# A change to a kernel

A Trainium2 kernel in Tile. Each change is traced through the code before it is run; then its result is given, and at the end why.

## The inputs

From the reference program:

~~~python
kernel_name = 'mk_conv_attn_hybrid_d2_conv_nhwc256_ae8ea6'
~~~

The reference program's inputs, by name, type and shape:

~~~text
x: float32 [4, 32, 96, 256]
L0_conv_t_in_w: float32 [1024, 256]
L0_conv_t_conv_w: float32 [512, 4]
L0_conv_t_conv_b: float32 [512]
L0_conv_t_xproj_w: float32 [48, 512]
L0_conv_t_dt_w: float32 [512, 16]
L0_conv_t_dt_b: float32 [512]
L0_conv_t_A_log: float32 [512, 16]
L0_conv_t_D: float32 [512]
L0_conv_t_out_w: float32 [256, 512]
L0_conv_d_in_w: float32 [1024, 256]
L0_conv_d_conv_w: float32 [512, 4]
L0_conv_d_conv_b: float32 [512]
L0_conv_d_xproj_w: float32 [48, 512]
L0_conv_d_dt_w: float32 [512, 16]
L0_conv_d_dt_b: float32 [512]
L0_conv_d_A_log: float32 [512, 16]
L0_conv_d_D: float32 [512]
L0_conv_d_out_w: float32 [256, 512]
L1_attn_Wt: float32 [256, 32]
L1_attn_Wx: float32 [256, 32]
L1_attn_bh: float32 [32]
L1_attn_Wa: float32 [32, 1]
L1_attn_ba: float32 [1]
L1_ffn_W_gat: float32 [256, 16]
L1_ffn_att_src: float32 [4, 4]
L1_ffn_att_dst: float32 [4, 4]
L1_ffn_b_gat: float32 [16]
L1_ffn_ln_gamma: float32 [16]
L1_ffn_ln_beta: float32 [16]
L1_ffn_W1: float32 [4, 256, 512]
L1_ffn_b1: float32 [4, 512]
L1_ffn_W2: float32 [4, 512, 256]
L1_ffn_b2: float32 [4, 256]
L1_ffn_edge_index: int32 [2, 1048576]
~~~

## The kernel

This version passes the check below. Parts that the changes do not touch are left out, as marked.

~~~python
from contextlib import ExitStack
from itertools import chain
import concourse.bass as bass
import concourse.tile as tile
from concourse import bass_isa, mybir
from concourse._compat import with_exitstack
F32 = mybir.dt.float32
I32 = mybir.dt.int32
U16 = mybir.dt.uint16
BF16 = mybir.dt.bfloat16
AF = mybir.ActivationFunctionType
ALU = mybir.AluOpType
AX = mybir.AxisListType
PSUM = bass.MemoryType.PSUM
P = 128
B, NV, S, C = 4, 32, 96, 256
TOK = NV * S
M = B * TOK
NT = TOK // P
KC = C // P
DI, DS, DR, DCONV = 512, 16, 16, 4
EC = DI // P
GN_G = 32
T = 384
# ... lines 25 to 31 stand in the diff
NQT = P // QU
KQ = TOK // NQT
# ... lines 34 to 40 stand in the diff
HF = HEADS * NEXP
NE = 1048576
EW = NE // P
E1, G1 = 128, 16
EU, EG = 32, 2
NH = M // P
VALID = 1 << 14
ROW = HEADS + HF
class Layer0:
    def __init__(self, ctx, tc, ident, a, x1):
        self.nc = nc = tc.nc
# ... lines 52 to 63 stand in the diff
        nc, wk, ps, const = self.nc, self.wk, self.ps, self.const
        gavg = const.tile([P, P], F32, tag="gavg", name="gavg")
        nc.sync.dma_start(gavg, self.a["gavg"])
        eps = const.tile([P, 1], F32, tag="eps", name="eps")
        nc.vector.memset(eps, 1e-5)
        self.gm = const.tile([P, KC, B], F32, tag="gm", name="gm")
        self.gr = const.tile([P, KC, B], F32, tag="gr", name="gr")
        HB = TOK // 2
        NB = HB // 512
        for b in range(B):
            gm = self.gm[:, :, b]
            mv = wk.tile([P, KC, 2], F32, tag="gmv", name="gmv")
            gv = wk.tile([P, KC], F32, tag="gv", name="gv")
# ... lines 77 to 83 stand in the diff
                nc.vector.bn_aggr(mv[:, k, :], stats.rearrange("p i n s -> p (i n s)"))
            pg = ps.tile([P, T], F32, tag="pp", name="pg")
            nc.tensor.matmul(pg[:, :KC], gavg, mv[:, :, 0], start=True, stop=True)
            nc.vector.tensor_copy(gm, pg[:, :KC])
            nc.vector.tensor_tensor(gv, mv[:, :, 0], gm, ALU.subtract)
            nc.vector.tensor_tensor(gv, gv, gv, ALU.mult)
            nc.vector.tensor_tensor(gv, gv, mv[:, :, 1], ALU.add)
            pg2 = ps.tile([P, T], F32, tag="pp", name="pg2")
# ... lines 92 to 289 stand in the diff
        self.ident, self.x1, self.x2, self.xn2T = ident, x1, x2, xn2T
        self.tab_s, self.tab_a = tab_s, tab_a
        pool = lambda name, bufs, **k: ctx.enter_context(tc.tile_pool(name=name, bufs=bufs, **k))
        const = self.const = pool("atc", 1)
        self.rows, self.th, self.wk = pool("atr", 2), pool("atb", TH_BUFS), pool("atw", 1)
        self.ps_e = pool("ate", PE_BUFS, space=PSUM)
        self.ps_v = pool("atv", PV_BUFS, space=PSUM)
        def load(name, shape, ap):
            t = const.tile(shape, F32, tag=name, name=name)
            nc.sync.dma_start(t, ap)
            return t
        self.wt = load("wt_rep", [P, KC, P], a["wt_rep"].rearrange("(k p) m -> p k m", p=P))
        self.wx = load("wx_rep", [P, KC, P], a["wx_rep"].rearrange("(k p) m -> p k m", p=P))
        self.bh = load("bh_rep", [P, 1], a["bh_rep"])
# ... lines 304 to 310 left out
        self.sel = const.tile([P, QU], F32, tag="sel", name="sel")
        nc.vector.tensor_tensor(self.sel, ident[:, :QU], ident[:, QU:2 * QU], ALU.add)
        for q in range(2, P // QU):
            nc.vector.tensor_tensor(self.sel, self.sel, ident[:, q * QU:(q + 1) * QU], ALU.add)
        self.state = [{} for _ in range(B)]
# ... lines 316 to 322 stand in the diff
    def inverse_roots(self, mv):
        rs = self.rows.tile([P, NT], F32, tag="lrs", name="lrs")
        self.nc.scalar.activation(rs, mv[:, :, 1], AF.Sqrt, bias=self.eps)
        self.nc.vector.reciprocal(rs, rs)
        return rs
    def normalized(self, to, of, mv, rs, n):
        self.nc.vector.tensor_scalar(to, of, mv[:, n, 0:1], rs[:, n:n + 1], ALU.subtract, ALU.mult)
    def statistics(self, mv, n, row):
        st = self.wk.tile([P, 6], F32, tag="lst", name="lst", bufs=2)
        self.nc.vector.bn_stats(st, row)
        self.nc.vector.bn_aggr(mv[:, n, :], st)
    def transposed(self, rows):
        t = self.wk.tile([P, KC, CT * P], F32, tag="xTc", name="xTc")
        pt = self.psum("pt")
        for k in range(KC):
            for i in range(CT):
                c0 = (k * CT + i) * P
                self.nc.tensor.transpose(pt[:, c0:c0 + P], rows[:, i, k * P:(k + 1) * P], self.ident)
        self.nc.vector.tensor_copy(t.rearrange("p k x -> p (k x)"), pt)
        return t
    def keys(self, b):
# ... lines 344 to 420 stand in the diff
        t, u = n // NU, n % NU
        if u == 0:
            s["mx"] = self.wk.tile([P, NU], F32, tag="mx", name="mx", bufs=3)
            s["pvs"] = self.wk.tile([P, NU, C + 1], F32, tag="pvs", name="pvs")
        mx, pvs = s["mx"], s["pvs"]
        nb = self.wk.tile([P, 1], F32, tag="nb", name="nb", bufs=2)
        pes = pe[:, :, :KQ // 2]
        nc.vector.tensor_reduce(mx[:, u:u + 1], pes, AX.XY, ALU.max)
        nc.vector.tensor_tensor(mx[:, u:u + 1], mx[:, u:u + 1], self.ba, ALU.add)
        nc.vector.tensor_tensor(nb, self.ba, mx[:, u:u + 1], ALU.subtract)
        pr = self.wk.tile([P, KQ], F32, tag="pr", name="pr")
        nc.scalar.activation(pr.rearrange("p (j x) -> p j x", j=2), pes, AF.Exp, bias=nb,
                             accum_out=pvs[:, u, C:])
        NK = KQ // P
        pT = self.wk.tile([P, NK, P], F32, tag="pT", name="pT")
        def turn(i0, i1):
            pt = self.psum("ptw")
            for i in range(i0, i1):
                nc.tensor.transpose(pt[:, (i - i0) * P:(i - i0 + 1) * P], pr[:, i * P:(i + 1) * P],
                                    self.ident)
            nc.vector.tensor_copy(pT[:, i0:i1, :].rearrange("p i x -> p (i x)"),
                                  pt[:, :(i1 - i0) * P])
        def values():
            pv = self.psum("pv")
            for i in range(NK):
# ... lines 446 to 455 stand in the diff
        NU = P // QU
        f = self.wk.tile([P, NU], F32, tag="f", name="f", bufs=2)
        x = self.wk.tile([P, C], F32, tag="x", name="x", bufs=2)
        row0 = b * TOK + t * P
        src = self.x1[b].rearrange("v s c -> (v s) c")[t * P:(t + 1) * P, :]
        def factors():
# ... lines 462 to 470 left out
        def factors2():
# ... lines 472 to 476 left out
        def together():
            sf = self.wk.tile([P, NU, QU], F32, tag="sf", name="sf")
            po = self.psum("po")
            for u in range(NU):
# ... lines 481 to 503 stand in the diff
                    nc.tensor.matmul(ph[:, i * HF:(i + 1) * HF], xT[:, k, i * P:(i + 1) * P],
                                     self.wg[:, k, :], start=(k == 0), stop=(k == KC - 1))
            hb = self.wk.tile([P, CT, ROW], F32, tag="hb", name="hb")
            db = self.wk.tile([P, CT, HEADS], F32, tag="db", name="db")
            nc.vector.tensor_copy(hb[:, :, HEADS:],
                                  ph[:, :CT * HF].rearrange("p (n f) -> p n f", f=HF))
            tmp = self.wk.tile([P, CT, HF], F32, tag="gtmp", name="gtmp")
            for rep, dst in ((self.asr, hb), (self.adr, db)):
                nc.vector.tensor_tensor(tmp, hb[:, :, HEADS:],
                                        rep.unsqueeze(1).to_broadcast([P, CT, HF]), ALU.mult)
                nc.vector.tensor_reduce(dst[:, :, 0:HEADS],
                                        tmp.rearrange("p n (h x) -> p n h x", x=NEXP),
# ... lines 516 to 553 stand in the diff
    move = p.tile([P, EW], U16, tag="move", name="move")
    count = p.tile([P, 1], F32, tag="count", name="count")
    nc.vector.tensor_scalar(bit, keep, -1.0, 1.0, ALU.mult, ALU.add)
    nc.vector.tensor_tensor_scan(move, bit, bit, 0.0, ALU.add, ALU.max)
# ... lines 558 to 568 left out
def steps_of(nc, p, count, name):
    most = p.tile([P, 1], F32, tag=f"m_{name}", name=f"m_{name}")
    steps = p.tile([P, 1], I32, tag=f"s_{name}", name=f"s_{name}")
# ... lines 572 to 574 left out
def graph_gates(tc, a, tab_s, tab_a, tab_d, gates):
    nc = tc.nc
    with ExitStack() as ctx:
        const = ctx.enter_context(tc.tile_pool(name="gc", bufs=1))
        def load(name, n):
            t = const.tile([P, n], F32, tag=name, name=name)
            nc.sync.dma_start(t, a[name])
            return t
# ... lines 583 to 604 left out
        acc = const.tile([P, NH, ROW], F32, tag="acc", name="acc")
# ... lines 606 to 629 left out
        with ExitStack() as ectx:
# ... lines 631 to 634 left out
            with tc.tile_pool(name="ge", bufs=2) as p:
# ... lines 636 to 647 left out
            with tc.tile_pool(name="g1", bufs=3) as p, \
                    tc.tile_pool(name="g1p", bufs=1, space=PSUM) as ps:
# ... lines 650 to 711 left out
        with tc.tile_pool(name="gf", bufs=1) as p:
# ... lines 713 to 767 left out
def experts(tc, a, x2, xn2T, gates, out):
    nc = tc.nc
    FC = FF // P
    TB = 512
    NQ = TB // P
    with ExitStack() as ctx:
        const = ctx.enter_context(tc.tile_pool(name="fc", bufs=1))
        io = ctx.enter_context(tc.tile_pool(name="fi", bufs=2))
        hp = ctx.enter_context(tc.tile_pool(name="fh", bufs=2))
        ps_h = ctx.enter_context(tc.tile_pool(name="fp", bufs=4, space=PSUM))
        ps_o = ctx.enter_context(tc.tile_pool(name="fo", bufs=4, space=PSUM))
# ... lines 779 to 794 left out
                h = hp.tile([P, FC, TB], F32, tag="h1", name="h1")
# ... lines 796 to 802 left out
                    po = ps_o.tile([P, TB], F32, tag="po", name="po3")
# ... lines 804 to 815 left out
    dram = ctx.enter_context(tc.tile_pool(name="dram", bufs=1, space=bass.MemoryType.DRAM))
    x1 = [dram.tile([NV, S, C], F32, tag=f"x1_{b}", name=f"x1_{b}") for b in range(B)]
    x2 = dram.tile([M, C], F32, tag="x2", name="x2")
# ... lines 819 to 823 left out
    ident = keep.tile([P, P], F32, tag="ident", name="ident")
# ... lines 825 to 884 left out
~~~

## The check

Each version is built for the chip and then run in the instruction-level simulator with its race detector on. The run must end, and the outputs must be finite and agree with the reference within bounds. A version can fail by a data race, a semaphore race, a deadlock, NaN or inf, wrong values, a read of memory that it has not written, or a refusal by the build. The simulator fills memory that was never written with NaN and refuses most reads of bytes that still belong to an earlier tile. Tile gives a tile its slot at its first write; tiles of one tag take their slots in the order in which the code first writes them, while other ready work may be reordered; a deadlock over slots is found when the kernel is built. The race detector takes semaphore waits and drains, with what follows from them, as order. Queue order serves between TensorE's matmuls and transposes, except in the row-tile case below; on another engine it does not order a compute instruction's write after an earlier compute instruction's read, whatever the distance. It also counts as data races, when nothing orders them, two engines on one PSUM bank and 32-partition quadrant, reads included; two matmuls from different row tiles of one tiling mode into one bank and quadrant; and two Pool instructions in which different Q7 cores both read or both write the same 16 partitions, the cores being counted from each operand's start partition. A wait on an engine's compute instruction covers its earlier compute instructions. Most reads of SBUF or PSUM bytes last written under another tensor's name are refused, padding included.

## Change 1, to the kernel above

~~~diff
--- before.py
+++ after.py
@@ -25,7 +25,7 @@
 NF = DR + 2 * DS
 SG = 4
 SB = 2
-PP_BUFS, PY_BUFS, DA_BUFS = 1, 1, 3
+DA_BUFS = 3
 U_ATT = 32
 R_ATT = P // U_ATT
 QU = 32
@@ -34,7 +34,6 @@
 LAG = 2
 CT = 2
 TH_BUFS, PE_BUFS, PV_BUFS = 3, 1, 1
-SPREAD = 0.95
 JB = 512
 NJ = TOK // JB
 HEADS, NEXP, FF = 4, 4, 512
@@ -52,12 +51,12 @@
         self.ident, self.a, self.x1 = ident, a, x1
         pool = lambda name, bufs, **k: ctx.enter_context(tc.tile_pool(name=name, bufs=bufs, **k))
         self.const, self.wk, self.st = pool("l0c", 1), pool("l0w", 1), pool("l0s", 2)
-        self.ps, self.ps_y = pool("l0p", PP_BUFS, space=PSUM), pool("l0y", PY_BUFS, space=PSUM)
+        self.ps, self.ps_u = pool("l0p", 1, space=PSUM), pool("l0u", 1, space=PSUM)
         self.dram = pool("l0d", 1, space=bass.MemoryType.DRAM)
         ps_a = pool("l0a", 1, space=PSUM)
         self.dA = [ps_a.tile([P, 512], F32, tag=f"dA{i}", name=f"dA{i}") for i in range(DA_BUFS)]
         self.turn = 0
-        self.xt = [self.dram.tile([KC, P, NV, S], F32, tag="xt", name="xt", bufs=2)
+        self.xt = [self.dram.tile([KC, P, NV, S], F32, tag="xt", name="xt", bufs=3)
                    for _ in range(B)]
         self.group_norm()
     def group_norm(self):
@@ -77,7 +76,7 @@
             for k in range(KC):
                 stats = wk.tile([P, 2, NB, 6], F32, tag="gst", name="gst")
                 for i in range(2):
-                    xs = self.st.tile([P, HB], F32, tag="h", name="xs")
+                    xs = wk.tile([P, HB], F32, tag="dt", name="xs", bufs=2)
                     nc.sync.dma_start(xs, self.a["xT"][k * P:(k + 1) * P, b, i * HB:(i + 1) * HB])
                     for j in range(NB):
                         nc.vector.bn_stats(stats[:, i, j, :], xs[:, j * 512:(j + 1) * 512])
@@ -92,198 +91,365 @@
             nc.tensor.matmul(pg2[:, :KC], gavg, gv, start=True, stop=True)
             nc.scalar.activation(self.gr[:, :, b], pg2[:, :KC], AF.Sqrt, bias=eps)
         nc.vector.reciprocal(self.gr, self.gr)
-    def weights(self, w, name, keys, bufs=1):
-        nc, t = self.nc, {}
-        def load(key, shape, ap, bufs=bufs):
-            if key in keys:
-                t[key] = self.const.tile(shape, F32, tag=f"w_{key}", name=f"{name}_{key}", bufs=bufs)
-                nc.sync.dma_start(t[key], ap)
+    def weights(self, way, keys, bufs=1):
+        nc, t, w = self.nc, {}, self.a[way]
         w_in = w["in_wT"].rearrange("(k p) e -> p k e", p=P)
-        load("in_x", [P, KC, DI], w_in[:, :, :DI])
-        load("in_z", [P, KC, DI], w_in[:, :, DI:])
-        load("conv", [P, EC, DCONV], w["conv_w"].rearrange("(c p) k -> p c k", p=P))
-        load("convb", [P, EC], w["conv_b"])
-        load("xproj", [P, EC, NF], w["xproj_wT"].rearrange("(c p) f -> p c f", p=P))
-        load("dt", [DR, DI], w["dt_wT"])
-        load("dtb", [P, EC], w["dt_b"])
-        load("A", [P, EC, DS], w["A_log"].rearrange("(c p) s -> p c s", p=P))
-        load("D", [P, EC], w["D"])
-        load("out", [P, EC, C], w["out_wT"].rearrange("(c p) d -> p c d", p=P))
-        if "A" in keys:
-            nc.scalar.activation(t["A"], t["A"], AF.Exp)
-            nc.vector.tensor_scalar(t["A"], t["A"], -1.0, None, ALU.mult)
-        for key in ("xproj", "D", "out"):
-            if key in keys:
-                nc.vector.tensor_scalar(t[key], t[key], 0.5, None, ALU.mult)
-        if "xproj" in keys:
-            b = t["xproj"][:, :, DR:DR + DS]
-            nc.vector.tensor_scalar(b, b, 0.5, None, ALU.mult)
+        aps = {
+            "in_x": ([P, KC, DI], w_in[:, :, :DI]),
+            "in_z": ([P, KC, DI], w_in[:, :, DI:]),
+            "conv": ([P, EC, DCONV], w["conv_w"].rearrange("(c p) k -> p c k", p=P)),
+            "convb": ([P, EC], w["conv_b"]),
+            "xproj": ([P, EC, NF], w["xproj_wT"].rearrange("(c p) f -> p c f", p=P)),
+            "dt": ([DR, DI], w["dt_wT"]),
+            "dtb": ([P, EC], w["dt_b"]),
+            "A": ([P, EC, DS], w["A_log"].rearrange("(c p) s -> p c s", p=P)),
+            "D": ([P, EC], w["D"]),
+            "out": ([P, EC, C], w["out_wT"].rearrange("(c p) d -> p c d", p=P)),
+        }
+        for key in keys:
+            shape, ap = aps[key]
+            t[key] = self.const.tile(shape, F32, tag=f"w_{key}", name=f"{way}_{key}", bufs=bufs)
+            nc.sync.dma_start(t[key], ap)
         return t
-    def front(self, b, way, i, blk):
+    def scale_front(self, t):
+        nc, x = self.nc, t["xproj"]
+        nc.vector.tensor_scalar(x, x, 0.5, None, ALU.mult)
+        nc.vector.tensor_scalar(x[:, :, DR:DR + DS], x[:, :, DR:DR + DS], 0.5, None, ALU.mult)
+    def scale_states(self, t):
+        nc = self.nc
+        nc.scalar.activation(t["A"], t["A"], AF.Exp)
+        nc.vector.tensor_scalar(t["A"], t["A"], -1.0, None, ALU.mult)
+        nc.vector.tensor_scalar(t["D"], t["D"], 0.5, None, ALU.mult)
+    def front(self, blk):
         nc, wk, ps = self.nc, self.wk, self.ps
-        L, ns = (S, T // NV) if way == "t" else (NV, T // NV)
-        blk.update(b=b, way=way, i=i, L=L)
-        if i == 0:
-            self.wf = self.weights(self.a[way], way, ("in_x", "conv", "convb", "xproj", "dt", "dtb"))
-        w = self.wf
-        xin = wk.tile([P, KC, T], F32, tag="xin", name="xin", bufs=2)
+        b, way, i, L = blk["b"], blk["way"], blk["i"], blk["L"]
+        ns = T // NV
+        jobs = {}
+        def at(slot):
+            return lambda f: jobs.setdefault(slot, []).append(f)
+        v = {}
+        @at(0 if way == "t" else 9)
+        def _():
+            v["xin"] = xin = wk.tile([P, KC, T], F32, tag="xin", name="xin", bufs=2)
+            for k in range(KC):
+                if way == "t":
+                    nc.sync.dma_start(xin[:, k, :],
+                                      self.a["xT"][k * P:(k + 1) * P, b, i * T:(i + 1) * T])
+                else:
+                    nc.sync.dma_start(xin[:, k, :].rearrange("p (v s) -> p v s", s=ns),
+                                      self.xt[b][k, :, :, i * ns:(i + 1) * ns])
+            if way == "t":
+                blk["x"] = lambda k: xin[:, k, :]
+            else:
+                blk["x"] = lambda k: xin[:, k, :].rearrange("p (v s) -> p s v", s=ns)
+            blk["xc"] = [None] * EC
         if way == "t":
-            for k in range(KC):
-                nc.sync.dma_start(xin[:, k, :],
-                                  self.a["xT"][k * P:(k + 1) * P, b, i * T:(i + 1) * T])
-                nc.vector.tensor_scalar(xin[:, k, :], xin[:, k, :], self.gm[:, k, b:b + 1],
-                                        self.gr[:, k, b:b + 1], ALU.subtract, ALU.mult)
-            x = blk["x"] = lambda k: xin[:, k, :]
-        else:
-            for k in range(KC):
-                nc.sync.dma_start(xin[:, k, :].rearrange("p (v s) -> p v s", s=ns),
-                                  self.xt[b][k, :, :, i * ns:(i + 1) * ns])
-            x = blk["x"] = lambda k: xin[:, k, :].rearrange("p (v s) -> p s v", s=ns)
-        yield
-        dt = wk.tile([P, EC, T], F32, tag="dt", name="dt", bufs=2)
-        blk["dt"], blk["xc"] = dt, []
-        for e in range(EC):
-            px = ps.tile([P, T], F32, tag="pp", name="px")
-            for k in range(KC):
-                nc.tensor.matmul(px, w["in_x"][:, k, e * P:(e + 1) * P], x(k),
-                                 start=(k == 0), stop=(k == KC - 1))
-            acc = wk.tile([P, T], F32, tag="acc", name="acc", bufs=2)
-            nc.vector.tensor_scalar(acc, px, w["conv"][:, e, DCONV - 1:DCONV],
-                                    w["convb"][:, e:e + 1], ALU.mult, ALU.add)
-            a3 = acc.rearrange("p (q l) -> p q l", l=L)
-            p3 = px.rearrange("p (q l) -> p q l", l=L)
-            for j in range(1, DCONV):
+            @at(8)
+            def _():
+                for k in range(KC):
+                    nc.vector.tensor_scalar(v["xin"][:, k, :], v["xin"][:, k, :],
+                                            self.gm[:, k, b:b + 1], self.gr[:, k, b:b + 1],
+                                            ALU.subtract, ALU.mult)
+        def conv(e, s_mm, s_c0, s_c1, s_th, s_out):
+            @at(s_mm)
+            def _():
+                v["px"] = ps.tile([P, T], F32, tag="pp", name="px")
+                for k in range(KC):
+                    nc.tensor.matmul(v["px"], self.wf["in_x"][:, k, e * P:(e + 1) * P],
+                                     blk["x"](k), start=(k == 0), stop=(k == KC - 1))
+            def tap(j):
+                a3 = v["acc"].rearrange("p (q l) -> p q l", l=L)
+                p3 = v["px"].rearrange("p (q l) -> p q l", l=L)
                 nc.vector.scalar_tensor_tensor(
-                    a3[:, :, j:], p3[:, :, :L - j], w["conv"][:, e, DCONV - 1 - j:DCONV - j],
+                    a3[:, :, j:], p3[:, :, :L - j], self.wf["conv"][:, e, DCONV - 1 - j:DCONV - j],
                     a3[:, :, j:], ALU.mult, ALU.add)
-            yield
-            xc = wk.tile([P, T], F32, tag="xc", name="xc", bufs=2 * EC - 1)
-            nc.scalar.activation(xc, acc, AF.Tanh, scale=0.5)
-            nc.vector.scalar_tensor_tensor(xc, xc, 1.0, acc, ALU.add, ALU.mult)
-            blk["xc"].append(xc)
-            yield
-        pd = ps.tile([P, T], F32, tag="pp", name="pd")
-        for e in range(EC):
-            nc.tensor.matmul(pd[:NF, :], w["xproj"][:, e, :], blk["xc"][e],
-                             start=(e == 0), stop=(e == EC - 1))
-        dbl = wk.tile([NF, T], F32, tag="dbl", name="dbl", bufs=1)
-        nc.vector.tensor_copy(dbl, pd[:NF, :])
-        blk["bc"] = self.dram.tile([2 * DS, T], F32, tag="bc", name="bc", bufs=3)
-        nc.sync.dma_start(blk["bc"], dbl[DR:, :])
-        yield
-        for e in range(EC):
-            pt = ps.tile([P, T], F32, tag="pp", name="pt")
-            nc.tensor.matmul(pt, w["dt"][:, e * P:(e + 1) * P], dbl[:DR, :], start=True, stop=True)
-            nc.vector.tensor_scalar(dt[:, e, :], pt, w["dtb"][:, e:e + 1], None, ALU.add)
-            yield
-        ua = self.st.tile([P, EC, T], F32, tag="h", name="ua")
-        ub = self.st.tile([P, EC, T], F32, tag="h", name="ub")
-        nc.vector.scalar_tensor_tensor(ua, dt, -1.0, dt, ALU.mult, ALU.min)
-        nc.scalar.activation(ua, ua, AF.Exp)
-        nc.gpsimd.tensor_scalar(ub, ua, 1.0, None, ALU.add)
-        nc.vector.scalar_tensor_tensor(ua, ub, 1.0, ua, ALU.subtract, ALU.subtract)
-        nc.scalar.activation(ub, ub, AF.Ln)
-        nc.gpsimd.tensor_tensor(ub, ub, ua, ALU.subtract)
-        nc.vector.scalar_tensor_tensor(dt, dt, 0.0, ub, ALU.max, ALU.add)
-        yield
-    def back(self, blk, step):
+            @at(s_c0)
+            def _():
+                v["acc"] = wk.tile([P, T], F32, tag="acc", name="acc", bufs=2)
+                nc.vector.tensor_scalar(v["acc"], v["px"], self.wf["conv"][:, e, DCONV - 1:DCONV],
+                                        self.wf["convb"][:, e:e + 1], ALU.mult, ALU.add)
+                tap(1)
+            @at(s_c1)
+            def _():
+                tap(2)
+                tap(3)
+                v["acc", e] = v["acc"]
+            @at(s_th)
+            def _():
+                xc = blk["xc"][e] = wk.tile([P, T], F32, tag="xc", name="xc", bufs=EC + 1)
+                nc.scalar.activation(xc, v["acc", e], AF.Tanh, scale=0.5)
+            @at(s_out)
+            def _():
+                xc = blk["xc"][e]
+                nc.vector.scalar_tensor_tensor(xc, xc, 1.0, v["acc", e], ALU.add, ALU.mult)
+        conv(0, 13, 14, 15, 16, 18)
+        conv(1, 19, 20, 21, 22, 24)
+        conv(2, 22, 23, 24, 25, 27)
+        conv(3, 25, 26, 27, 29, 30)
+        @at(31)
+        def _():
+            v["pd"] = ps.tile([P, T], F32, tag="pp", name="pd")
+            for e in range(EC):
+                nc.tensor.matmul(v["pd"][:NF, :], self.wf["xproj"][:, e, :], blk["xc"][e],
+                                 start=(e == 0), stop=(e == EC - 1))
+        @at(32)
+        def _():
+            v["dbl"] = wk.tile([NF, T], F32, tag="acc", name="dbl", bufs=2)
+            nc.vector.tensor_copy(v["dbl"], v["pd"][:NF, :])
+            blk["bc"] = self.dram.tile([2 * DS, T], F32, tag="bc", name="bc", bufs=3)
+            nc.sync.dma_start(blk["bc"], v["dbl"][DR:, :])
+            blk["dt"] = wk.tile([P, EC, T], F32, tag="dt", name="dt", bufs=2)
+            v["ua"] = wk.tile([P, EC, T], F32, tag="ua", name="ua")
+            v["ub"] = wk.tile([P, EC, T], F32, tag="ub", name="ub")
+        def step(e, s_mm, s_out):
+            @at(s_mm)
+            def _():
+                v["pt"] = ps.tile([P, T], F32, tag="pp", name="pt")
+                nc.tensor.matmul(v["pt"], self.wf["dt"][:, e * P:(e + 1) * P], v["dbl"][:DR, :],
+                                 start=True, stop=True)
+            @at(s_out)
+            def _():
+                bias = self.wf["dtb"][:, e:e + 1]
+                nc.vector.tensor_scalar(blk["dt"][:, e, :], v["pt"], bias, None, ALU.add)
+        step(0, 33, 33)
+        step(1, 34, 35)
+        step(2, 36, 36)
+        step(3, 37, 37)
+        @at(38)
+        def _():
+            nc.gpsimd.tensor_scalar(v["ua"], blk["dt"], 0.0, None, ALU.abs_max)
+        @at(40)
+        def _():
+            nc.scalar.activation(v["ua"], v["ua"], AF.Exp, scale=-1.0)
+        @at(41)
+        def _():
+            nc.gpsimd.tensor_scalar(v["ub"], v["ua"], 1.0, None, ALU.add)
+        @at(42)
+        def _():
+            nc.vector.scalar_tensor_tensor(v["ua"], v["ub"], 1.0, v["ua"], ALU.subtract,
+                                           ALU.subtract)
+        @at(44)
+        def _():
+            nc.scalar.activation(v["ub"], v["ub"], AF.Ln)
+        @at(45)
+        def _():
+            nc.gpsimd.tensor_tensor(v["ub"], v["ub"], v["ua"], ALU.subtract)
+        @at(47)
+        def _():
+            nc.vector.scalar_tensor_tensor(blk["dt"], blk["dt"], 0.0, v["ub"], ALU.max, ALU.add)
+        return jobs
+    def broadcast(self, blk, name, i):
+        t = self.st.tile([P, SB, T], F32, tag=name, name=name)
+        o = i * SB % DS + (DS if name == "bC" else 0)
+        self.nc.sync.dma_start(
+            t, blk["bc"][o:o + SB, :].unsqueeze(0).to_broadcast([P, SB, T]))
+        blk.setdefault(name, {})[i] = t
+    def back(self, blk, then):
         nc, wk, st, ps = self.nc, self.wk, self.st, self.ps
         L = blk["L"]
-        if blk["i"] == 0:
-            for t in self.dA:
-                nc.vector.memset(t[:, :T].rearrange("p (q l) -> p q l", l=L)[:, :, 0:1], 0.0)
-            self.wb = self.weights(self.a[blk["way"]], blk["way"], ("in_z", "A", "D", "out"))
-        w, x, dt = self.wb, blk["x"], blk["dt"]
-        out = blk["out"] = []
+        jobs, later = {}, {}
+        NG = DS // SG
+        HALF = SG // SB
+        y = blk["y"] = [None] * EC
+        z = {}
+        def put(slot, f):
+            where, slot = (jobs, slot) if slot < 48 else (later, slot - 48)
+            where.setdefault(slot, []).append(f)
+        def fetch(name, j):
+            n = EC * NG * HALF
+            if j < n or then:
+                self.broadcast(blk if j < n else then, name, j % n)
         def inner(t):
             return t.rearrange("p (q l) -> p q l", l=L)[:, :, 1:]
+        def decays(e, i):
+            def f():
+                for s in range(2):
+                    dA = self.dA[self.turn % DA_BUFS]
+                    self.turn += 1
+                    z["dA", e, i + s] = dA
+                    nc.scalar.activation(inner(dA[:, :T]), inner(blk["dt"][:, e, :]), AF.Exp,
+                                         scale=blk["w"]["A"][:, e, i + s:i + s + 1])
+            return f
+        def inputs(e, j):
+            def f():
+                dB = z["dB"] = st.tile([P, SB, T], F32, tag="dB", name="dB", bufs=1)
+                nc.vector.tensor_tensor(dB, blk["bB"].pop(j),
+                                        z["dtu"].unsqueeze(1).to_broadcast([P, SB, T]), ALU.mult)
+                fetch("bB", j + 2)
+            return f
+        def scans(e, i, j):
+            def f():
+                h = z["h", j] = st.tile([P, SB, T], F32, tag="h", name="h", bufs=3)
+                for s in range(SB):
+                    nc.vector.tensor_tensor_scan(h[:, s, :], z.pop(("dA", e, i + s))[:, :T],
+                                                 z["dB"][:, s, :], 0.0, ALU.mult, ALU.add)
+            return f
+        def outputs(j):
+            def f():
+                h = z["h", j]
+                nc.gpsimd.tensor_tensor(h, h, blk["bC"].pop(j), ALU.mult)
+                fetch("bC", j + 2)
+            return f
+        def sums(e, j):
+            def f():
+                h0, h1 = z.pop(("h", j)), z.pop(("h", j + 1))
+                nc.gpsimd.tensor_tensor(h0, h0, h1, ALU.add)
+                nc.gpsimd.tensor_tensor(h0[:, 0, :], h0[:, 0, :], h0[:, 1, :], ALU.add)
+                nc.gpsimd.tensor_tensor(y[e], y[e], h0[:, 0, :], ALU.add)
+            return f
+        def begin(e):
+            def f():
+                z["dtu"] = self.ps_u.tile([P, T], F32, tag="dtu", name="dtu")
+                nc.vector.tensor_tensor(z["dtu"], blk["dt"][:, e, :], blk["xc"][e], ALU.mult)
+            return f
+        def skip(e):
+            def f():
+                y[e] = wk.tile([P, T], F32, tag="y", name="y", bufs=EC + 1)
+                nc.gpsimd.tensor_scalar(y[e], blk["xc"][e], blk["w"]["D"][:, e:e + 1], None,
+                                        ALU.mult)
+            return f
+        def gate(e):
+            def f():
+                nc.gpsimd.tensor_tensor(y[e], y[e], z["zs", e], ALU.mult)
+            return f
+        def gate_product(e):
+            def f():
+                z["pz"] = ps.tile([P, T], F32, tag="pp", name="pz")
+                for k in range(KC):
+                    nc.tensor.matmul(z["pz"], blk["w"]["in_z"][:, k, e * P:(e + 1) * P],
+                                     blk["x"](k), start=(k == 0), stop=(k == KC - 1))
+            return f
+        def gate_tanh(e):
+            def f():
+                z["zs", e] = wk.tile([P, T], F32, tag="zs", name="zs")
+                nc.scalar.activation(z["zs", e], z["pz"], AF.Tanh, scale=0.5)
+            return f
+        def gate_out(e):
+            def f():
+                nc.vector.scalar_tensor_tensor(z["zs", e], z["zs", e], 1.0, z["pz"], ALU.add,
+                                               ALU.mult)
+            return f
         for e in range(EC):
-            py = self.ps_y.tile([P, T], F32, tag="py", name="py")
-            dtu = wk.tile([P, T], F32, tag="dtu", name="dtu", bufs=2)
-            nc.gpsimd.tensor_tensor(dtu, dt[:, e, :], blk["xc"][e], ALU.mult)
-            for g in range(DS // SG):
-                h = st.tile([P, SG, T], F32, tag="h", name="h")
-                for s0 in range(0, SG, SB):
-                    i0 = g * SG + s0
-                    bB = st.tile([P, SB, T], F32, tag="bB", name="bB")
-                    bC = st.tile([P, SB, T], F32, tag="bC", name="bC")
-                    for t, o in ((bB, 0), (bC, DS)):
-                        row = blk["bc"][o + i0:o + i0 + SB, :]
-                        nc.sync.dma_start(t, row.unsqueeze(0).to_broadcast([P, SB, T]))
-                    dB = st.tile([P, SB, T], F32, tag="dB", name="dB", bufs=1)
-                    nc.vector.tensor_tensor(dB, bB, dtu.unsqueeze(1).to_broadcast([P, SB, T]),
-                                            ALU.mult)
-                    for s in range(SB):
-                        dA = self.dA[self.turn % DA_BUFS]
-                        self.turn += 1
-                        nc.scalar.activation(inner(dA[:, :T]), inner(dt[:, e, :]), AF.Exp,
-                                             scale=w["A"][:, e, i0 + s:i0 + s + 1])
-                        nc.vector.tensor_tensor_scan(h[:, s0 + s, :], dA[:, :T], dB[:, s, :], 0.0,
-                                                     ALU.mult, ALU.add)
-                    hs = h[:, s0:s0 + SB, :]
-                    nc.gpsimd.tensor_tensor(hs, hs, bC, ALU.mult)
-                n = SG // 2
-                while n:
-                    nc.gpsimd.tensor_tensor(h[:, :n, :], h[:, :n, :], h[:, n:2 * n, :], ALU.add)
-                    n //= 2
-                nc.tensor.matmul(py, self.ident, h[:, 0, :], start=(g == 0),
-                                 stop=(g == DS // SG - 1))
-                step()
-                yield
-            pz = ps.tile([P, T], F32, tag="pp", name="pz")
-            for k in range(KC):
-                nc.tensor.matmul(pz, w["in_z"][:, k, e * P:(e + 1) * P], x(k),
-                                 start=(k == 0), stop=(k == KC - 1))
-            zs = wk.tile([P, T], F32, tag="zs", name="zs", bufs=2)
-            nc.scalar.activation(zs, pz, AF.Tanh, scale=0.5)
-            nc.vector.scalar_tensor_tensor(zs, zs, 1.0, pz, ALU.add, ALU.mult)
-            yv = wk.tile([P, T], F32, tag="yv", name="yv", bufs=EC)
-            nc.vector.scalar_tensor_tensor(yv, blk["xc"][e], w["D"][:, e:e + 1], py,
-                                           ALU.mult, ALU.add)
-            nc.gpsimd.tensor_tensor(yv, yv, zs, ALU.mult)
-            out.append(yv)
+            for g in range(NG):
+                m = e * NG + g
+                s, j, i = 3 * m, HALF * m, g * SG
+                if g == 0:
+                    put(s, begin(e))
+                put(s, inputs(e, j))
+                put(s, decays(e, i))
+                put(s + 1, scans(e, i, j))
+                put(s + 1, inputs(e, j + 1))
+                put(s + 1, decays(e, i + SB))
+                put(s + 2, scans(e, i + SB, j + 1))
+                put(s + 2, outputs(j))
+                put(s + 3, outputs(j + 1))
+                put(s + 3, sums(e, j))
+            put(12 * e + 1, skip(e))
+            put(12 * e + 4, gate_product(e))
+            put(12 * e + 5, gate_tanh(e))
+            put(12 * e + 6, gate_out(e))
+            put(12 * e + 12, gate(e))
+        return jobs, later
     def end(self, blk):
-        nc, wk, ps, w = self.nc, self.wk, self.ps, self.wb
-        b, i, yv = blk["b"], blk["i"], blk["out"]
+        nc, wk, ps = self.nc, self.wk, self.ps
+        b, i, y = blk["b"], blk["i"], blk["y"]
         ns, nv, nq = T // NV, T // S, P // NV
-        if blk["way"] == "t":
-            for k in range(KC):
-                po = ps.tile([P, T], F32, tag="pp", name="po")
-                for e in range(EC):
-                    nc.tensor.matmul(po, w["out"][:, e, k * P:(k + 1) * P], yv[e],
-                                     start=(e == 0), stop=(e == EC - 1))
-                xo = wk.tile([P, T], F32, tag="xo", name="xo", bufs=1)
-                nc.vector.tensor_copy(xo, po)
-                nc.sync.dma_start(self.xt[b][k, :, i * nv:(i + 1) * nv, :],
-                                  xo.rearrange("p (v s) -> p v s", s=S))
-            return
-        for q in range(T // P):
-            s0 = i * ns + q * nq
-            xr = wk.tile([P, C], F32, tag="xr", name="xr", bufs=2)
-            nc.sync.dma_start(xr, self.a["x"][b, :, s0:s0 + nq, :].rearrange("v s c -> s v c"))
-            po = ps.tile([P, T], F32, tag="pp", name="po2")
-            for e in range(EC):
-                nc.tensor.matmul(po[:, :C], yv[e][:, q * P:(q + 1) * P], w["out"][:, e, :],
-                                 start=(e == 0), stop=(e == EC - 1))
-            nc.vector.tensor_tensor(xr, xr, po[:, :C], ALU.add)
-            nc.sync.dma_start(self.x1[b][:, s0:s0 + nq, :].rearrange("v s c -> s v c"), xr)
+        jobs, v = {}, {}
+        def first(k):
+            def f():
+                po = v["po"] = ps.tile([P, T], F32, tag="pp", name="po")
+                w = blk["wo"]["out"]
+                if blk["way"] == "t":
+                    for e in range(EC):
+                        nc.tensor.matmul(po, w[:, e, k * P:(k + 1) * P], y[e],
+                                         start=(e == 0), stop=(e == EC - 1))
+                else:
+                    s0 = i * ns + k * nq
+                    v["xr"] = wk.tile([P, C], F32, tag="xo", name="xr")
+                    nc.sync.dma_start(v["xr"],
+                                      self.a["x"][b, :, s0:s0 + nq, :].rearrange("v s c -> s v c"))
+                    for e in range(EC):
+                        nc.tensor.matmul(po[:, :C], y[e][:, k * P:(k + 1) * P], w[:, e, :],
+                                         start=(e == 0), stop=(e == EC - 1))
+            return f
+        def second(k):
+            def f():
+                if blk["way"] == "t":
+                    xo = wk.tile([P, T], F32, tag="xo", name="xo")
+                    nc.vector.tensor_copy(xo, v["po"])
+                    nc.sync.dma_start(self.xt[b][k, :, i * nv:(i + 1) * nv, :],
+                                      xo.rearrange("p (v s) -> p v s", s=S))
+                else:
+                    s0 = i * ns + k * nq
+                    nc.vector.tensor_tensor(v["xr"], v["xr"], v["po"][:, :C], ALU.add)
+                    nc.sync.dma_start(self.x1[b][:, s0:s0 + nq, :].rearrange("v s c -> s v c"),
+                                      v["xr"])
+            return f
+        for k, (s0, s1) in zip(range(KC if blk["way"] == "t" else T // P),
+                               ((2, 3), (7, 8), (9, 11))):
+            jobs[s0], jobs[s1] = [first(k)], [second(k)]
+        return jobs
     def run(self):
-        order = [(b, way, i) for b in range(B) for way in "td" for i in range(TOK // T)]
-        ahead = None
-        for n, key in enumerate(order):
-            if ahead is None:
-                blk = {}
-                ahead = self.front(*key, blk)
-            for _ in ahead:
-                yield key[0], False, 3.0
-            now, ahead = blk, None
-            if n + 1 < len(order) and (key[1], order[n + 1][1]) != ("t", "d"):
-                blk = {}
-                ahead = self.front(*order[n + 1], blk)
-            for _ in self.back(now, lambda: next(ahead, None) if ahead is not None else None):
-                yield key[0], False, 10.0
-            self.end(now)
-            yield key[0], key[1:] == ("d", TOK // T - 1), 3.0
+        order, NBLK = [], TOK // T
+        for b in range(B):
+            order += [(b, "t", i) for i in range(1 if b else 0, NBLK)]
+            if b + 1 < B:
+                order.append((b + 1, "t", 0))
+            order += [(b, "d", i) for i in range(NBLK)]
+        blocks = [{"b": b, "way": w, "i": i, "L": S if w == "t" else NV} for b, w, i in order]
+        FRONT, STATES = ("in_x", "conv", "convb", "xproj", "dt", "dtb"), ("A", "D", "in_z")
+        def states_weights(blk):
+            blk["w"] = {**self.weights(blk["way"], ("A", "D"), 2), **self.weights(blk["way"], ("in_z",))}
+            self.scale_states(blk["w"])
+        first = blocks[0]
+        self.wf = self.weights(first["way"], FRONT)
+        self.scale_front(self.wf)
+        states_weights(first)
+        for slot, fs in sorted(self.front(first).items()):
+            for f in fs:
+                f()
+            yield None
+        left, ending = {}, {}
+        for n, blk in enumerate(blocks):
+            then = blocks[n + 1] if n + 1 < len(blocks) else None
+            old = blocks[n - 1] if n else None
+            fresh = then and n + 2 < len(blocks) and blocks[n + 2]["way"] != then["way"]
+            if old is None or old["way"] != blk["way"]:
+                for t in self.dA:
+                    self.nc.vector.memset(
+                        t[:, :T].rearrange("p (q l) -> p q l", l=blk["L"])[:, :, 0:1], 0.0)
+            if old is None:
+                for j in range(2):
+                    for name in ("bB", "bC"):
+                        self.broadcast(blk, name, j)
+            jobs, later = self.back(blk, then)
+            ahead = self.front(then) if then else {}
+            for slot in range(48):
+                fs = left.get(slot, []) + jobs.get(slot, []) + ending.get(slot, []) + ahead.get(slot, [])
+                for f in fs:
+                    f()
+                if slot == 12:
+                    if old is None or old["way"] != blk["way"]:
+                        blk["wo"] = self.weights(blk["way"], ("out",))
+                        w = blk["wo"]["out"]
+                        self.nc.vector.tensor_scalar(w, w, 0.5, None, ALU.mult)
+                    else:
+                        blk["wo"] = old["wo"]
+                if slot == 42 and then:
+                    if then["way"] == blk["way"]:
+                        then["w"] = blk["w"]
+                    else:
+                        states_weights(then)
+                    if fresh:
+                        self.wf = self.weights(blocks[n + 2]["way"], FRONT)
+                        self.scale_front(self.wf)
+                yield (old["b"] if old and slot == 11 and (old["way"], old["i"]) == ("d", NBLK - 1)
+                       else None)
+            left, ending = later, self.end(blk)
+        for slot in range(12):
+            for f in left.get(slot, []) + ending.get(slot, []):
+                f()
+            yield blocks[-1]["b"] if slot == 11 else None
 class Attention:
     def __init__(self, ctx, tc, ident, a, x1, x2, xn2T, tab_s, tab_a):
         self.nc = nc = tc.nc
@@ -316,7 +482,7 @@
     def psum(self, name):
         return self.ps_v.tile([P, JB], F32, tag="pv", name=name)
     def tiles_of(self, x, j):
-        t = self.wk.tile([P, CT, C], F32, tag="x4", name="x4")
+        t = self.wk.tile([P, CT, C], F32, tag="x4", name="x4", bufs=2)
         self.nc.sync.dma_start(
             t, x[j * CT * P:(j + 1) * CT * P, :].rearrange("(n p) c -> p n c", p=P))
         return t
@@ -344,77 +510,104 @@
         nc, s = self.nc, self.state[b]
         x1 = self.x1[b].rearrange("v s c -> (v s) c")
         mv = s["mv"] = self.rows.tile([P, NT, 2], F32, tag="mv1", name="mv1")
-        for j in range(NT // CT):
-            x = self.tiles_of(x1, j)
+        N = NT // CT
+        x = self.tiles_of(x1, 0)
+        for j in range(N):
+            ahead = self.tiles_of(x1, (j + 1) % N)
             for i in range(CT):
                 self.statistics(mv, j * CT + i, x[:, i, :])
-            yield 1.0
+            x = ahead
+            yield
         rs = s["rs"] = self.inverse_roots(mv)
-        krep = s["krep"] = self.rows.tile([P, TOK], F32, tag="krep", name="krep")
-        qsel = s["qsel"] = self.rows.tile([P, TOK // R_ATT], F32, tag="qsel", name="qsel")
+        krep = self.rows.tile([P, TOK], F32, tag="krep", name="krep")
+        qsel = self.rows.tile([P, TOK // R_ATT], F32, tag="qsel", name="qsel")
         W = CT * P
-        for j in range(NT // CT):
-            x = self.tiles_of(x1, j)
+        for j in range(N):
+            ahead = self.tiles_of(x1, j + 1) if j + 1 < N else None
             for i in range(CT):
                 self.normalized(x[:, i, :], x[:, i, :], mv, rs, j * CT + i)
+            yield
             xT = self.transposed(x)
-            yield 2.0
+            x = ahead
+            yield
             pq = self.psum("pq")
-            for k in range(KC):
-                nc.tensor.matmul(pq[:, :W], self.wt[:, k, :], xT[:, k, :], start=(k == 0),
-                                 stop=(k == KC - 1))
+            for c0, w in ((0, self.wt), (W, self.wx)):
+                for k in range(KC):
+                    nc.tensor.matmul(pq[:, c0:c0 + W], w[:, k, :], xT[:, k, :], start=(k == 0),
+                                     stop=(k == KC - 1))
             for r in range(R_ATT):
                 rp = slice(r * U_ATT, (r + 1) * U_ATT)
                 nc.vector.tensor_copy(
                     qsel[rp, j * W // R_ATT:(j + 1) * W // R_ATT],
                     pq[rp, :W].rearrange("p (g r) -> p g r", r=R_ATT)[:, :, r])
-            yield 2.0
-            pk = self.psum("pk")
-            for k in range(KC):
-                nc.tensor.matmul(pk[:, :W], self.wx[:, k, :], xT[:, k, :], start=(k == 0),
-                                 stop=(k == KC - 1))
-            nc.vector.tensor_scalar(krep[:, j * W:(j + 1) * W], pk[:, :W], self.bh, None, ALU.add)
-            yield 2.0
-    def values_of(self, b):
+            nc.vector.tensor_scalar(krep[:, j * W:(j + 1) * W], pq[:, W:2 * W], self.bh, None,
+                                    ALU.add)
+            if j == N - 1:
+                s["krep"], s["qsel"] = krep, qsel
+            yield
+    def load_values(self, b):
         s = self.state[b]
         xn = s["xn"] = self.rows.tile([P, NT, C], F32, tag="xn", name="xn", bufs=1)
         src = self.x1[b].rearrange("v s c -> (v s) c").rearrange("(n p) c -> p n c", p=P)
         for q in range(NJ):
             self.nc.sync.dma_start(xn[:, q * 4:(q + 1) * 4, :], src[:, q * 4:(q + 1) * 4, :])
-        for n in range(NT):
-            self.normalized(xn[:, n, :], xn[:, n, :], s["mv"], s["rs"], n)
         s["mv2"] = self.rows.tile([P, NT, 2], F32, tag="mv2", name="mv2")
-    def units(self, b):
-        nc, s = self.nc, self.state[b]
+    def normalize_values(self, b, q):
+        s = self.state[b]
+        for n in range(q * NT // 6, (q + 1) * NT // 6):
+            self.normalized(s["xn"][:, n, :], s["xn"][:, n, :], s["mv"], s["rs"], n)
+    def units(self, side):
+        nc = self.nc
         todo, behind = [], []
         NK = QU // R_ATT
+        PER = TOK // R_ATT
         def scores(pe, k, th):
             for j in range(2):
                 for q in range(NQT):
                     c0 = q * KQ + j * KQ // 2
                     nc.tensor.matmul(pe[q * QU:(q + 1) * QU, j, :KQ // 2], self.wa[:, k, :],
                                      th[:, c0:c0 + KQ // 2], start=(k == 0), stop=(k == NK - 1))
-        for i in range(TOK // R_ATT + LAG):
-            if i < TOK // R_ATT:
+        def beside():
+            while side:
+                try:
+                    return next(side[0])
+                except StopIteration:
+                    side.pop(0)
+        i = 0
+        while i < B * PER + LAG or todo:
+            b, col = divmod(i, PER)
+            if b < B and "krep" not in self.state[b]:
+                yield "wait"
+                beside()
+                continue
+            if b < B:
+                s = self.state[b]
                 th = self.th.tile([P, TOK], F32, tag="th", name="th")
-                nc.scalar.activation(th, s["krep"], AF.Tanh, bias=s["qsel"][:, i:i + 1])
+                nc.scalar.activation(th, s["krep"], AF.Tanh, bias=s["qsel"][:, col:col + 1])
                 behind.append(th)
-            if i == LAG:
-                self.values_of(b)
-            if i >= LAG:
+            yield b
+            busy = None
+            if behind and i >= LAG:
                 n, k = divmod(i - LAG, NK)
                 if k == 0:
                     pe = self.ps_e.tile([P, 2, JB], F32, tag="pe", name="pe")
                 scores(pe, k, behind.pop(0))
                 if k == NK - 1:
                     assert not todo
-                    todo = self.unit_tail(b, n, pe)
-                elif todo:
-                    todo.pop(0)()
-            yield
-        for f in todo:
-            f()
-            yield
+                    todo = self.unit_tail(*divmod(n, TOK // QU), pe)
+                    busy = True
+            if todo and busy is None:
+                busy = todo.pop(0)()
+            if b < B and col == LAG + 3:
+                self.load_values(b)
+            if b < B and LAG + 4 <= col < LAG + 10:
+                self.normalize_values(b, col - LAG - 4)
+            if b and col == LAG + 10:
+                side.append(self.after(b - 1))
+            if busy is None:
+                beside()
+            i += 1
+        side.append(self.after(B - 1))
     def unit_tail(self, b, n, pe):
         nc, s = self.nc, self.state[b]
         NU = P // QU
@@ -446,10 +639,14 @@
                 for q in range(NQT):
                     nc.tensor.matmul(pv[q * QU:(q + 1) * QU, :C], pT[:, i, q * QU:(q + 1) * QU],
                                      s["xn"][:, q * NK + i, :], start=(i == 0), stop=(i == NK - 1))
-            nc.vector.tensor_copy(pvs[:, u, :C], pv[:, :C])
-        steps = [lambda: turn(0, 4), lambda: turn(4, NK), values]
+            s["pv"] = pv
+            return "pv"
+        def kept():
+            nc.vector.tensor_copy(pvs[:, u, :C], s["pv"][:, :C])
+        steps = [lambda: turn(0, 4), lambda: turn(4, NK), values, kept]
         if u == NU - 1:
-            steps += self.tile_tail(b, t, mx, pvs)
+            first, *rest = self.tile_tail(b, t, mx, pvs)
+            steps = steps[:3] + [lambda: (kept(), first())[1]] + rest
         return steps
     def tile_tail(self, b, t, mx, pvs):
         nc, s = self.nc, self.state[b]
@@ -481,23 +678,33 @@
                 nc.vector.tensor_scalar(sf[:, u, :], self.sel, f[:, u:u + 1], None, ALU.mult)
                 nc.tensor.matmul(po[u * QU:(u + 1) * QU, :C + 1], sf[:, u, :], pvs[:, u, :],
                                  start=True, stop=True)
+            s["po"] = po
+            return "po"
+        def outputs():
+            po = s["po"]
             sm = self.wk.tile([P, 1], F32, tag="sm", name="sm", bufs=2)
             nc.vector.reciprocal(sm, po[:, C:C + 1])
             nc.vector.scalar_tensor_tensor(x, po[:, :C], sm, x, ALU.mult, ALU.add)
             self.statistics(s["mv2"], t, x)
             nc.sync.dma_start(self.x2[row0:row0 + P, :], x)
-        return [factors, factors2, together]
+        return [factors, factors2, together, outputs]
     def after(self, b):
         nc, mv = self.nc, self.state[b]["mv2"]
+        N = NT // CT
+        x2 = self.x2[b * TOK:(b + 1) * TOK, :]
+        x = self.tiles_of(x2, 0)
         rs = self.inverse_roots(mv)
-        for j in range(NT // CT):
+        yield
+        for j in range(N):
             rowsd = slice(b * TOK + j * CT * P, b * TOK + (j + 1) * CT * P)
-            x = self.tiles_of(self.x2[b * TOK:(b + 1) * TOK, :], j)
+            ahead = self.tiles_of(x2, j + 1) if j + 1 < N else None
             for i in range(CT):
                 self.normalized(x[:, i, :], x[:, i, :], mv, rs, j * CT + i)
+            yield
             xT = self.transposed(x)
             nc.sync.dma_start(self.xn2T[:, :, rowsd].rearrange("k p m -> p k m"), xT)
-            yield 2.0
+            x = ahead
+            yield
             ph = self.psum("ph")
             for i in range(CT):
                 for k in range(KC):
@@ -516,38 +723,25 @@
                                         AX.X, ALU.add)
             nc.sync.dma_start(self.tab_s[rowsd, :].rearrange("(n p) f -> p n f", p=P), hb)
             nc.sync.dma_start(self.tab_a[rowsd, :].rearrange("(n p) f -> p n f", p=P), db)
-            yield 2.0
+            yield
 def layers(tc, ident, a, x1, x2, xn2T, tab_s, tab_a):
+    E = mybir.EngineType
     with ExitStack() as ctx:
         l0 = Layer0(ctx, tc, ident, a, x1)
         att = Attention(ctx, tc, ident, a, x1, x2, xn2T, tab_s, tab_a)
-        flow = l0.run()
-        def first_layer(b):
-            for _, done, worth in flow:
-                yield worth
-                if done:
-                    return
-        for part in (first_layer(0), att.keys(0)):
-            for _ in part:
-                pass
-        STEPS = TOK // R_ATT
-        for b in range(B):
-            beside, worth = [], 0.0
-            if b > 0:
-                beside.append(att.after(b - 1))
-                worth += 4.0 * NT / CT
-            if b + 1 < B:
-                beside += [first_layer(b + 1), att.keys(b + 1)]
-                worth += TOK // T * 2 * (4 * EC * 10.0 + 3.0) + 14 * 3.0 + 7.0 * NT / CT
-            beside, due = chain(*beside), 0.0
-            for _ in att.units(b):
-                due += worth / (SPREAD * STEPS)
-                while due > 0:
-                    due -= next(beside, worth)
-            for _ in beside:
-                pass
-        for _ in att.after(B - 1):
-            pass
+        flow, side = l0.run(), []
+        with tc.manual_schedule(engines={E.PE, E.Activation, E.DVE, E.Pool}):
+            def slot():
+                done = next(flow, None)
+                if done is not None:
+                    side.append(att.keys(done))
+            while not side:
+                slot()
+            for now in att.units(side):
+                slot()
+            for part in side:
+                for _ in part:
+                    pass
 def packed_edges(nc, p, keep, values):
     go = p.tile([P, EW], U16, tag="go", name="go")
     bit = p.tile([P, EW], U16, tag="bit", name="bit")
~~~

### Trace

1. Hunks, in order.
   - Constants: `PP_BUFS`, `PY_BUFS` and `SPREAD` go; `DA_BUFS` stays 3.
   - Layer0 pools: the `py` PSUM pool becomes `l0u` (one bank, `dtu`); DRAM tag `xt` goes from 2 to 3 bufs, for four tiles.
   - `group_norm`: `xs` moves to tag `dt`.
   - `weights`, `front`, `back`, `end`, `run`: work becomes jobs in 48 slots per block, with a new block order. Tags: `acc` (2, shared with `dbl`), `xc` and `y` (5), `zs` (1), `h` (3), `dB` (1), `bB`/`bC` (2), `pp` (1).
   - Attention: `x4` gets 2 bufs with a prefetch; `krep`/`qsel` are published late; `units` runs over all batches; `unit_tail` and `tile_tail` steps are split.
   - `layers`: `tc.manual_schedule` on PE, Activation, DVE and Pool; one Layer0 slot per attention step.

2. PSUM banks: `l0p` 1, `l0u` 1, `dA` 3, `pe` [P,2,512] F32 2, `pv` 1. That is 8 of 8, so it fits. `dtu` is written by `nc.vector` and read as the only PSUM input of the `dB` product, which is legal. The new `nc.gpsimd` operands (`xc`, `D`, `y`, `zs`, `h`, `bC`, `ua`, `ub`, `dt`) are all SBUF, as the Trainium skill's PSUM page requires of GpSimd.

3. Can tag `pp` with one buffer deadlock? Users by slot: `end` 2-3, gate 4-6, `end` 7-8 and 9-11, conv 13-15, gate 16-18, conv 19-21, 22-24, 25-27, gate 28-30, `pd` 31-32, `pt` 33, 34-35, 36, 37, gate 40-42. No two overlap, so each tile's last read is in the code before the next first write. Closed.

4. `acc`: conv tiles at 14, 20, 23, 26 and `dbl` at 32. The tile at 23 takes the slot of the one at 14, finished at 18; 26 takes the one of 20, finished at 24; `dbl` takes the one of 23, finished at 27. `dbl` is last read at 37, long before the next block's 20. Closed.

5. `xc`, 5 bufs: new tiles at 16, 22, 25, 29. The second needs the old `xc[0]` released (`skip(0)`, slot 1), the third `xc[1]` (slot 13), the fourth `xc[2]` (`skip(2)`, slot 25). `y`: new at 1, 13, 25, 37; the one at 13 reuses the previous block's `y[0]`, last read by `first(2)` at slot 9. `zs`: written 12e+5, last read by `gate` at 12e+12, before 12e+17. Closed.

6. `dA`: each `decays` writes two and the scans read them one slot later. At s+1, `scans` is put before the new `decays`, so three tiles suffice. Zero columns are rewritten where the way changes, and the strided `inner` writes cover the rest. `h`: two live from s+1 to s+3, then a third at s+4. `bB`/`bC`: each fetch follows the read that frees its slot; fetches for the next block begin with `inputs` j=30 at slot 45, and `bc` is written at 32. Closed.

7. Weights: `in_z` (one buffer) is reloaded at slot 42, after `gate_product(3)` at 40. Front weights are reloaded at 42, after their last use at 37. `out` is reloaded at 12, after `end` finishes at 11. Closed.

8. Attention: `pv` stays live between `values` and `kept`, but `values` returns "pv", so `beside()` is skipped in that step. A unit of the last kind has 7 steps and 8 trips, so `assert not todo` holds. `xn` is reloaded at col 5, and the previous batch's `values` runs at col 4 (its last `unit_tail` is made at col 1). `after(b-1)` is appended at col 12, past `outputs` at col 8. `krep` for batch 2 is written around i=1500, while batch 0's tanh reads end at 767. Closed.

9. Now the DRAM tile `xt`. `end` of a "t" block writes `self.xt[b][k, :, i * nv:(i + 1) * nv, :]`, nv=4; it is made at the bottom of the loop (`left, ending = later, self.end(blk)`), so it runs in the next block's slots: `second(0)` at 3, `second(1)` at 8. `front` of a "d" block reads `self.xt[b][k, :, :, i * ns:(i + 1) * ns]`, all 32 v, in slot 9 of the block before it. Is the last t chunk always written before that read?

10. Batch 0: the order is (0,t,0..7), (1,t,0), (0,d,0). `end` of (0,t,7) runs in block (1,t,0) at slots 3 and 8; the front of (0,d,0) runs in the same block at slot 9. 8 precedes 9, so this is sound. Batches 1 and 2 have the same inserted block (2,t,0) or (3,t,0).

11. Batch 3: `if b + 1 < B` is false, so nothing is inserted. The order ends (3,t,1..7), (3,d,0..7). In block (3,t,7), `then` is (3,d,0), and `ahead = self.front(then)` runs its slot 9 there. `ending` in that block belongs to (3,t,6), which writes v 24..27. `end` of (3,t,7), which writes v 28..31, is only created after all 48 slots and runs at slots 3 and 8 of block (3,d,0). The DMA for (3,d,0) therefore reads v 28..31, s 0..11 of `xt[3]`, whose first write stands later in the code.

12. Can Tile repair this? It orders accesses by their place in the traced code; the later store becomes a write after a read, and would wait for the load. Nothing delays the load until a store that follows it. So no data race arises: the order is fixed, but the wrong way round.

13. What do those bytes hold? `xt[3]` is first written at the end of (3,t,0), and up to this load only its v 0..27 are written. In v 28..31 the bytes are still unwritten. The stated check refuses a read of memory that the version has not written, so the run stops at this load. Were it not refused, the values would be NaN and batch 3's output wrong.

14. Does (3,d,1) repeat it? Its front runs in block (3,d,0) at slot 9, after the stores at 3 and 8, so only the first d block of batch 3 is affected.

15. Weighing: slot rotations, banks and schedule order close, so no deadlock at build is found; the SBUF total cannot be formed, as allocations are left out. The one fault is certain on every schedule: the load of (3,d,0) reads a quarter-block of `xt[3]` that is still unwritten. The forecast is a refused read of unwritten memory; NaN in the output is the lesser alternative.

Verdict before the run: it reads memory that it has not written, or goes out of bounds (chance of passing: 4 in 100).

### Result

The version was refused by the build.

~~~text
AssertionError: tensor_scalar on nc.gpsimd: op0=abs_max and op1=bypass must each be one of bypass, add, subtract, mult, max, min, is_equal, is_gt, is_ge, is_le, is_lt, the Pool engine's TENSOR_SCALAR op set (neuron-cc: NCC_IXCG966 "Instruction engine check failed (Pool)"; a bit-vector op pair is a Vector-engine-only form there, NCC_IBIR766). not_equal and the bit-vector ops run on nc.vector.tensor_scalar; divide, pow, mod and abs_max on neither engine's tensor_scalar
  line 739, in layers: slot()
  line 735, in slot: done = next(flow, None)
  line 410, in run: f()
  line 220, in _: nc.gpsimd.tensor_scalar(v["ua"], blk["dt"], 0.0, None, ALU.abs_max)
~~~

## Trying a fix

The build refuses line 220, the slot-38 job of `front`: `nc.gpsimd.tensor_scalar(v["ua"], blk["dt"], 0.0, None, ALU.abs_max)`. The change put the magnitude on Pool, whose `tensor_scalar` lacks `abs_max`; VectorE's lacks it too. No other printed Pool instruction uses it. A repair can give |dt| on Pool with listed operations: dt - 2*min(dt, 0), rounding-free, leaves the `scale=-1.0` Exp valid. The stop came in the first block, hiding the fault of steps 11 to 13. Batch 3 has no block between (3,t,7) and (3,d,0), so the slot-9 load precedes the stores of v 28..31. That needs `front` of (3,d,0) run after those stores, beside `ending`, in 48 slots without `back` jobs, followed by its first broadcasts.

~~~diff
--- before.py
+++ after.py
@@ -218,5 +218,6 @@
         @at(38)
         def _():
-            nc.gpsimd.tensor_scalar(v["ua"], blk["dt"], 0.0, None, ALU.abs_max)
+            nc.gpsimd.tensor_scalar(v["ua"], blk["dt"], 0.0, 2.0, ALU.min, ALU.mult)
+            nc.gpsimd.tensor_tensor(v["ua"], blk["dt"], v["ua"], ALU.subtract)
         @at(40)
         def _():
@@ -423,6 +424,7 @@
                     for name in ("bB", "bC"):
                         self.broadcast(blk, name, j)
-            jobs, later = self.back(blk, then)
-            ahead = self.front(then) if then else {}
+            hold = then and then["b"] == blk["b"] and then["way"] != blk["way"]
+            jobs, later = self.back(blk, None if hold else then)
+            ahead = self.front(then) if then and not hold else {}
             for slot in range(48):
                 fs = left.get(slot, []) + jobs.get(slot, []) + ending.get(slot, []) + ahead.get(slot, [])
@@ -447,4 +449,14 @@
                        else None)
             left, ending = later, self.end(blk)
+            if hold:
+                ahead = self.front(then)
+                for slot in range(48):
+                    for f in left.get(slot, []) + ending.get(slot, []) + ahead.get(slot, []):
+                        f()
+                    yield None
+                left, ending = {}, {}
+                for j in range(2):
+                    for name in ("bB", "bC"):
+                        self.broadcast(then, name, j)
         for slot in range(12):
             for f in left.get(slot, []) + ending.get(slot, []):
~~~

Pool now gets only `min`, `mult` and `subtract`, all in place on the same partitions. The extra 48 slots occur once, put the stores at slots 3 and 8 before the load at 9, and keep every `pp` turn; `krep` of batch 3 comes later, which the "wait" branch covers without a live `pv` tile. The SBUF total with the new `ua` and `ub` tags rests on left-out allocations, and later code was never built, so a hidden fault remains possible. Chance of passing: 70 in 100.

The patched version passed the check.

The patched version builds and passes the check (it was not run on a chip). It cures the refusal and keeps the magnitude on Pool. The `hold` hunk was tested by no run alone, and it gives up the overlap of (3,d,0)'s front with `back` of (3,t,7). "Without `back` jobs" is false: `left` holds that block's last ones. "All in place" is false: both new instructions read `blk["dt"]` and write `v["ua"]`.

## Why change 1 failed

The rule comes from the message: both operations of a Pool `tensor_scalar` have to be in the set that it lists. Before the change, `nc.vector.scalar_tensor_tensor` formed −|dt| with `ALU.mult` and `ALU.min`, so no such operation reached Pool. For the order in batch 3, the old `run` had kept a "t" block's `end` ahead of the next "d" block's `front`.

On a chip. The build refuses this version, so no program exists and nothing reaches a chip.

The trace in hindsight. Step 2 went wrong. It passed "the new `nc.gpsimd` operands" after looking only at which memory they lie in, and never at the operations. No step quoted `ALU.abs_max`. The other printed Pool `tensor_scalar` calls use `ALU.add`, as before the change, and `ALU.mult`, new in `skip`. That alone would not have proved `abs_max` illegal.

The order fault in steps 9 to 13 stands in the code for batch 3, and the `hold` hunk mends it. The failing version stopped before reaching it, and no run had the Pool repair without `hold`, so how it would have shown is not known. Step 15 is false where it calls this "The one fault": the operation in slot 38 was another, and it came first. Its "quarter-block" is wrong too: v 28..31 is 4 of the 32 v that the load reads, an eighth.

Step 8's counts hold. A last unit's list has `turn`, `turn`, `values`, the merged `kept` with `first`, then `factors2`, `together` and `outputs`: seven. The tail is made at col 1, and seven pops at cols 2 to 8 put `outputs` at col 8.

To carry over. When a change moves an elementwise step to another engine or rewrites its ALU operations, check each operation against that engine's op set for that instruction, as well as the memory of its operands; here `abs_max` was new to `nc.gpsimd.tensor_scalar`.
